# A change to a kernel

A Trainium2 kernel in raw Bass. Each change is traced through the code before it is run; then its result is given, and at the end why.

## The inputs

From the reference program:

~~~python
kernel_name = 'mk_gnn_preln_d2_gnn_r16_6123b6'
~~~

The reference program's inputs, by name, type and shape:

~~~text
x: float32 [3125, 256]
src: int32 [100000]
dst: int32 [100000]
edge_weight: float32 [100000]
L0_gnn_W1: float32 [256, 256]
L0_gnn_b1: float32 [256]
L0_gnn_g1: float32 [256]
L0_gnn_be1: float32 [256]
L0_gnn_W2: float32 [256, 256]
L0_gnn_b2: float32 [256]
L0_gnn_g2: float32 [256]
L0_gnn_be2: float32 [256]
L0_gnn_Wp: float32 [256, 256]
L0_gnn_bp: float32 [256]
L1_gnn_W1: float32 [256, 512]
L1_gnn_attn_l1: float32 [8, 64]
L1_gnn_attn_r1: float32 [8, 64]
L1_gnn_W2: float32 [512, 256]
L1_gnn_attn_l2: float32 [1, 256]
L1_gnn_attn_r2: float32 [1, 256]
~~~

## The kernel

This version passes the check below. Parts that the changes do not touch are left out, as marked.

~~~python
from contextlib import ExitStack
import concourse.bass as bass
from concourse import mybir
F32 = mybir.dt.float32
I32 = mybir.dt.int32
BF16 = mybir.dt.bfloat16
ALU = mybir.AluOpType
ACT = mybir.ActivationFunctionType
AX = mybir.AxisListType.X
P = 128
N = 3125
NB = 25
NP = NB * P
LAST = N - (NB - 1) * P
E = 100000
CH = 256
NC = 391
EP = NC * CH
J = EP // P
EFULL = (P - 1) * J
NS = E // CH + NB
NG = (J + 15) // 16
D = 256
BIG = 1.0e30
EPS = 1e-5
class Eng:
    def __init__(self, sem):
        self.sem, self.n, self.q, self.seen = sem, 0, [], {}
    def need(self, *toks):
        for t in toks:
            if t is None:
                continue
            sem, v = t
            if self.seen.get(id(sem), 0) < v:
                self.seen[id(sem)] = v
                self.q.append(lambda e, sem=sem, v=v: e.wait_ge(sem, v))
    def do(self, f, *toks):
        self.need(*toks)
        self.n += 1
        self.q.append(lambda e: f(e).then_inc(self.sem, 1))
        return self.sem, self.n
    def raw(self, f, *toks):
        self.need(*toks)
        self.q.append(f)
    def replay(self, e):
        for f in self.q:
            f(e)
class Landing:
    def __init__(self, sem):
        self.sem, self.n = sem, 0
    def go(self, eng, f, *toks):
        eng.need(*toks)
        self.n += 16
        eng.q.append(lambda e: f(e).then_inc(self.sem, 16))
        return self.sem, self.n
def program(nc, x, src, dst, ew, w1, b1, g1, be1, w2, b2, g2, be2, wp, bp,
            gw1, al1, ar1, gw2, al2, ar2, out):
    ctx = ExitStack()
    with ctx:
        def sb(name, shape, dt=F32):
            return ctx.enter_context(nc.sbuf_tensor(name, shape, dt))
        def psum(name, shape):
            return ctx.enter_context(nc.psum_tensor(name, shape, F32))
        def sem(name):
            return ctx.enter_context(nc.semaphore(name))
        def dram(name, shape, dt=F32):
            return nc.dram_tensor(name, shape, dt).ap()
        V, T, A, G, S = (Eng(sem(f"s_{n}")) for n in "vtags")
        lands = {}
        def land(name):
            if name not in lands:
                lands[name] = Landing(sem(f"l_{name}"))
            return lands[name]
        t0 = dram("t0", [NP, D])
        t1 = dram("t1", [NP, D])
        t2 = dram("t2", [NP, 2 * D])
        t3 = dram("t3", [NP, D])
# ... lines 78 to 91 left out
        a1 = sb("a1", [P, NB, D])
        xres = sb("xres", [P, NB, D])
# ... lines 94 to 106 left out
        w1s = sb("w1s", [P, 2, D])
        w2s = sb("w2s", [P, 2, D])
        wps = sb("wps", [P, 2, D])
        gw1s = sb("gw1s", [P, 2, 528])
        gw2s = sb("gw2s", [P, 4, 258])
        vec = sb("vec", [P, 7, D])
# ... lines 113 to 127 left out
        exb = sb("exb", [P, 8, 16])
        yt = sb("yt", [P, 2, 512])
        stat = sb("stat", [P, NB, 6])
        mv = sb("mv", [P, NB, 2])
        rstd = sb("rstd", [P, NB])
        nmr = sb("nmr", [P, NB])
        elr = sb("elr", [P, NB, 16])
        den = sb("den", [P, NB, 8])
        sidx = sb("sidx", [P, NB], I32)
        deg = sb("deg", [P, NB])
        acol = sb("acol", [P, 4])
        ct = sb("ct", [8, 2, P + 1])
        cin = sb("cin", [P, 8])
        ps = psum("ps", [P, 8 * 512])
        pbig = [ps[:, 1024 * i:1024 * (i + 1)] for i in range(3)]
        tp = [ps[:, 512 * i:512 * (i + 1)] for i in (4, 5)]
        mp = [ps[:, 512 * i:512 * (i + 1)] for i in (6, 7)]
        def bc(ap, shape):
            return ap.to_broadcast(shape)
        c_i = G.do(lambda e: e.iota(iota[:, :], [[1, P]], base=0, channel_multiplier=0, allow_small_or_imprecise_dtypes=True))
        c_ib = G.do(lambda e: e.iota(iotab[:, :], [[1, P]], base=0, channel_multiplier=0, allow_small_or_imprecise_dtypes=True))
        c_ic = G.do(lambda e: e.iota(ioc[:, :], [[1, 32]], base=0, channel_multiplier=0, allow_small_or_imprecise_dtypes=True))
        c_s = G.do(lambda e: e.iota(sio[:, :], [[P, 4]], base=0, channel_multiplier=1, allow_small_or_imprecise_dtypes=True))
        c_pi = G.do(lambda e: e.iota(pidx[:, :], [[1, 1]], base=0, channel_multiplier=1, allow_small_or_imprecise_dtypes=True))
        c_z = G.do(lambda e: e.memset(ident[:, :], 0.0))
        c_id = G.do(lambda e: e.affine_select(out=ident[:, :], in_=ident[:, :], compare_op=ALU.not_equal, fill=1.0, base=0,
                                              pattern=[[-1, P]], channel_multiplier=1), c_z)
        c_on = G.do(lambda e: e.memset(ones[:, :], 1.0))
        c_zu = G.do(lambda e: e.memset(upper[:, :], 0.0))
        c_up = G.do(lambda e: e.affine_select(out=upper[:, :], in_=upper[:, :], compare_op=ALU.is_ge, fill=1.0, base=0,
                                              pattern=[[-1, P]], channel_multiplier=1), c_zu)
# ... lines 159 to 162 left out
        m3 = V.do(lambda e: e.memset(w_n, 0.0))
        m4 = V.do(lambda e: e.memset(xres[:, NB - 1, :], 0.0))
        def nat(t, d, name, dep):
            lt = None
            for lo, p0, pn in ((0, 0, P - 1), (EFULL, P - 1, 1)):
                n = J if pn > 1 else E - EFULL
                lt = land(name).go(S, lambda e, lo=lo, p0=p0, pn=pn, n=n: e.dma_start(
                    t[p0:p0 + pn, 0:n], d[lo:lo + pn * n].rearrange("(p n) -> p n", n=n)), dep)
            return lt
        d_dst = nat(dst_n, dst, "dst", m1)
        half = 12
        d_x = land("x").go(S, lambda e: e.dma_start(xres[:, 0:half, :], x[0:half * P, :].rearrange("(b p) n -> p b n", p=P)))
# ... lines 175 to 177 left out
        d_x = land("x").go(S, lambda e: e.dma_start(xres[0:LAST, NB - 1, :], x[(NB - 1) * P:N, :]), m4)
# ... lines 179 to 183 left out
        d_edp = land("edp").go(S, lambda e: e.dma_start(edp_d[EP + 1:EP + 2].rearrange("(p n) -> p n", n=1), ends[:, 1:2]), ce)
        for t, d in ((w1s, w1), (w2s, w2), (wps, wp)):
            d_wt = land("wt").go(S, lambda e, t=t, d=d: e.dma_start(t[:, :, :], d.rearrange("(k p) n -> p k n", p=P)))
        land("wt").go(S, lambda e: e.dma_start(gw1s[:, :, 0:512], gw1.rearrange("(k p) n -> p k n", p=P)))
        land("wt").go(S, lambda e: e.dma_start(gw2s[:, :, 0:D], gw2.rearrange("(k p) n -> p k n", p=P)))
        for i, d in enumerate((b1, g1, be1, b2, g2, be2, bp)):
            land("wt").go(S, lambda e, i=i, d=d: e.dma_start(vec[:, i, :], d.rearrange("(o n) -> o n", o=1).to_broadcast([P, D])))
        for i, d in enumerate((al1, ar1)):
            land("wt").go(S, lambda e, i=i, d=d: e.dma_start(
                att1[:, i, :], d.rearrange("h d -> (h d)").rearrange("(o n) -> o n", o=1).to_broadcast([P, 512])))
        for i, d in enumerate((al2, ar2)):
            d_wt = land("wt").go(S, lambda e, i=i, d=d: e.dma_start(att2[:, i, :], d.to_broadcast([P, D])))
        cnt = small[:, 0:NB]
        junk = a3[:, 0:J]
        c0 = V.do(lambda e: e.memset(cnt, 0.0))
        for b in range(1, NB):
            c0 = V.do(lambda e, b=b: e.tensor_scalar(junk, dst_n[:, :], float(P * b), None, ALU.is_lt, ALU.add,
                                                     accum_out=small[:, b:b + 1]), d_dst, c0)
        eb = T.do(lambda e: e.matmul(tp[0][:, 0:NB], ones[:, :], cnt, start=True, stop=True), c0, c_on)
        v = V.do(lambda e: e.tensor_copy(smalli[:, 0:NB], tp[0][:, 0:NB]), eb)
        v = V.do(lambda e: e.tensor_scalar(smalli[:, 32:32 + NB], smalli[:, 0:NB], 8, None, ALU.arith_shift_right), v)
        v = V.do(lambda e: e.tensor_copy(small[:, 32:32 + NB], smalli[:, 32:32 + NB]), v)
        v = V.do(lambda e: e.tensor_tensor(small[:, 64:64 + NB], small[:, 32:32 + NB], ioc[:, 0:NB], ALU.add), v, c_ic)
        cmp = small[:, 128:128 + 96].rearrange("p (k b) -> p k b", k=4)
        v = V.do(lambda e: e.tensor_tensor(cmp, bc(sio[:, :].rearrange("p (k o) -> p k o", o=1), [P, 4, 24]),
                                           bc(small[:, 65:65 + 24].rearrange("p (o b) -> p o b", o=1), [P, 4, 24]),
                                           ALU.is_ge), v, c_s)
        bs = small[:, 256:260]
# ... lines 212 to 219 left out
        for i, (name, d, dep) in enumerate((("rs", es_d, d_es), ("rd", ed_d, d_ed), ("rw", ewt_d, d_ew))):
# ... lines 221 to 234 left out
        n = 0
        banks = tp + mp
        tabs = []
        for f, dep, tab in ((rsf, v_rs, srci), (rdf, v_rd, dl), (a0[:, 2048:3072], rows["rw"], wsl)):
            for j in range(2):
                bk = banks[n % 4]
                for k in range(4):
                    t = T.do(lambda e, f=f, j=j, k=k, bk=bk: e.transpose(
                        bk[:, P * k:P * (k + 1)], f[:, CH * k + j:CH * (k + 1):2], ident[:, :]), dep, c_id, w[n % 4], v)
                w[n % 4] = V.do(lambda e, tab=tab, j=j, bk=bk: e.tensor_copy(tab[:, j, :], bk[:, :]), t)
                tabs.append(w[n % 4])
                n += 1
        v_tab = tabs[-1]
        v_ndl = V.do(lambda e: e.tensor_scalar(ndl[:, :, :], dl[:, :, :], -1.0, None, ALU.mult), v_tab)
        for i, (q, tab) in enumerate(((bs, br), (cs, cr))):
            t = T.do(lambda e, q=q, i=i: e.transpose(banks[i][0:4, 0:P], q, ident[:, :]), v_tab)
            v_reg = V.do(lambda e, i=i, tab=tab: e.tensor_copy(tab[:, :], banks[i][0:4, 0:P]), t)
        def stats(b, ap, *deps):
            s = V.do(lambda e: e.bn_stats(stat[:, b, :], ap), *deps)
            return V.do(lambda e: e.bn_aggr(mv[:, b, :], stat[:, b, :]), s)
        def scales(dep):
            s = V.do(lambda e: e.tensor_scalar(nmr[:, :], mv[:, :, 1], EPS, None, ALU.add), dep)
            s = A.do(lambda e: e.activation(rstd[:, :], nmr[:, :], ACT.Sqrt), s)
            s = V.do(lambda e: e.reciprocal(rstd[:, :], rstd[:, :]), s)
            s = V.do(lambda e: e.tensor_tensor(nmr[:, :], mv[:, :, 0], rstd[:, :], ALU.mult), s)
            return V.do(lambda e: e.tensor_scalar(nmr[:, :], nmr[:, :], -1.0, None, ALU.mult), s)
        def norm(b, o, i, func, *deps):
            return A.do(lambda e: e.activation(o, i, func, bias=nmr[:, b:b + 1], scale=rstd[:, b:b + 1]), *deps)
        GRP = 5
        def store(t, name, b, tok):
            if b % GRP == GRP - 1:
                return land(name).go(S, lambda e: e.dma_start(
                    t[(b - GRP + 1) * P:(b + 1) * P, :].rearrange("(b p) n -> p b n", p=P), a1[:, b - GRP + 1:b + 1, :]), tok)
            return None
        for b in range(NB):
            v = stats(b, xres[:, b, :], d_x)
        v = scales(v)
        for b in range(NB):
            a = norm(b, a1[:, b, :], xres[:, b, :], ACT.Relu, v)
            store(t0, "t0", b, a)
        NR = 6
        ring_free = [None] * 8
        oh_free = [None] * 4
        ps_free = [None] * 3
        ex_free = [None] * 8
        regs = {}
        def block_of(e, s):
            if s % 4 == 0:
                if "b" not in regs:
                    regs["b"] = [e.alloc_register(f"rb{i}") for i in range(4)]
                k = s // P
                e.load(regs["b"], br[k:k + 1, s % P:s % P + 4])
            return e.snap(regs["b"][s % 4], min_val=0, max_val=NB - 1)
        def chunk_of(e, s):
            if s % 4 == 0:
                if "c" not in regs:
                    regs["c"] = [e.alloc_register(f"rc{i}") for i in range(4)]
                k = s // P
                e.load(regs["c"], cr[k:k + 1, s % P:s % P + 4])
            return e.snap(regs["c"][s % 4], min_val=0, max_val=NC - 1)
        def aggregate(name, table, mode, acc, start, side=None):
            F = 512 if mode == "heads" else 256
            W = {"weights": 256, "heads": 520, "one": 257}[mode]
# ... lines 298 to 302 left out
            for s in range(NS):
# ... lines 304 to 349 left out
                def evac(s=s, t=t, pp=pp):
                    def add(e):
                        b = block_of(e, s)
                        d = acc[:, bass.ds(b * W, W)]
                        if mode == "one":
                            d = acc[:, bass.ds(b * W, 256)]
                            return e.tensor_tensor(d, d, pp[:, 0:256], ALU.add)
                        return e.tensor_tensor(d, d, pp[:, 0:W], ALU.add)
                    tok = V.do(add, t, done, v_reg)
                    if mode == "one":
                        def add2(e):
                            b = e.snap(regs["b"][s % 4], min_val=0, max_val=NB - 1)
                            d = acc[:, bass.ds(b * W + 256, 1)]
                            return e.tensor_tensor(d, d, pp[:, 512:513], ALU.add)
                        tok = V.do(add2)
                    ps_free[s % 3] = tok
                    return tok
                pend.append(evac)
                if side is not None:
                    side(s)
            for f in pend:
                done = f()
            return done
        dn = [0]
        tfree, mfree, yfree = [None, None], [None, None], [None, None]
        def dense(inp, K, ws, Nc, dep, extra=0):
            i = dn[0] % 2
            dn[0] += 1
            for k in range(K):
                t = T.do(lambda e, k=k: e.transpose(tp[i][:, P * k:P * (k + 1)], inp[:, P * k:P * (k + 1)], ident[:, :]),
                         dep, c_id, tfree[i])
            c = A.do(lambda e: e.activation(yt[:, i, 0:P * K], tp[i][:, 0:P * K], ACT.Copy), t, yfree[i])
            tfree[i] = c
            for k in range(K):
                t = T.do(lambda e, k=k: e.matmul(mp[i][:, 0:Nc], yt[:, i, P * k:P * (k + 1)], ws[:, k, 0:Nc],
                                                 start=(k == 0), stop=(k == K - 1)), c, d_wt, mfree[i])
            if extra:
                for k in range(K):
                    t = T.do(lambda e, k=k: e.matmul(pbig[i][:, 0:extra], yt[:, i, P * k:P * (k + 1)], ws[:, k, Nc:Nc + extra],
                                                     start=(k == 0), stop=(k == K - 1)))
            yfree[i] = t
            return i, t
        a1f = a1[:, :, :].rearrange("p b n -> p (b n)")
        hb = a0[:, 6400:12800].rearrange("p (b n) -> p b n", n=D)
        lo = a0[:, 0:J]
        hi = a0[:, 800:800 + J]
        dti = a0[:, 1600:1600 + J].bitcast(I32)
        ohl = a0[:, 2400:2400 + 2 * 1024].bitcast(BF16).rearrange("p (u j d) -> p u j d", u=2, j=16)
        ohh = a0[:, 5000:5000 + 2 * 256].bitcast(BF16).rearrange("p (u j d) -> p u j d", u=2, j=16)
        hst = {"free": [None, None], "t": None}
        def bits():
            v = V.do(lambda e: e.tensor_scalar(dti, dst_n[:, :], 127, None, ALU.bitwise_and), v_reg)
            v = V.do(lambda e: e.tensor_copy(lo, dti), v)
            v = V.do(lambda e: e.tensor_scalar(dti, dst_n[:, :], 7, None, ALU.arith_shift_right), v)
            hst["v"] = V.do(lambda e: e.tensor_copy(hi, dti), v)
        def histogram(s):
            if s % 8 != 4 or s // 8 >= 49:
                return
            g = s // 8
            j0, jn = 16 * g, min(16, J - 16 * g)
            u = g % 2
            v1 = V.do(lambda e: e.tensor_tensor(ohl[:, u, 0:jn, :], bc(iotab[:, :].rearrange("p (o d) -> p o d", o=1), [P, jn, P]),
                                                bc(lo[:, j0:j0 + jn].rearrange("p (j o) -> p j o", o=1), [P, jn, P]), ALU.is_equal),
                      c_ib, hst["v"], hst["free"][u])
            v2 = V.do(lambda e: e.tensor_tensor(ohh[:, u, 0:jn, 0:NB], bc(iotab[:, 0:NB].rearrange("p (o d) -> p o d", o=1), [P, jn, NB]),
                                                bc(hi[:, j0:j0 + jn].rearrange("p (j o) -> p j o", o=1), [P, jn, NB]), ALU.is_equal))
            for i in range(jn):
                t = T.do(lambda e, i=i: e.matmul(mp[0][:, 0:NB], ohl[:, u, i, :], ohh[:, u, i, 0:NB],
                                                 start=(j0 + i == 0), stop=(j0 + i == J - 1)), v2)
            hst["free"][u] = hst["t"] = t
        bits()
        d_t0 = land("t0").sem, land("t0").n
        tok = aggregate("l0", t0, "weights", a1f, d_t0, histogram)
        v = V.do(lambda e: e.tensor_copy(deg[:, :], mp[0][:, 0:NB]), hst["t"])
        t = T.do(lambda e: e.matmul(tp[0][:, 0:NB], ones[:, :], deg[:, :], start=True, stop=True), v)
        t = T.do(lambda e: e.matmul(tp[1][:, 0:NB], upper[:, :], deg[:, :], start=True, stop=True), c_up)
        v = V.do(lambda e: e.tensor_copy(small[:, 0:NB], tp[0][:, 0:NB]), t)
        v = V.do(lambda e: e.tensor_tensor_scan(small[:, 32:32 + NB], ones[:, 0:NB], small[:, 0:NB], 0.0, ALU.mult, ALU.add), v)
        v = V.do(lambda e: e.tensor_tensor(small[:, 64:64 + NB], small[:, 32:32 + NB], small[:, 0:NB], ALU.subtract), v)
        v = V.do(lambda e: e.tensor_tensor(small[:, 64:64 + NB], small[:, 64:64 + NB], tp[1][:, 0:NB], ALU.add), v)
        v = V.do(lambda e: e.tensor_scalar(small[:, 96:96 + NB], deg[:, :], 0.0, 1.0e6, ALU.is_equal, ALU.mult), v)
        v = V.do(lambda e: e.tensor_tensor(small[:, 64:64 + NB], small[:, 64:64 + NB], small[:, 96:96 + NB], ALU.add), v)
        v_sidx = V.do(lambda e: e.tensor_copy(sidx[:, :], small[:, 64:64 + NB]), v)
        tfree[0] = tfree[1] = mfree[0] = v_sidx
        def conv_dense(tok, ws, ib, last):
            for b in range(NB):
                i, t = dense(a1[:, b, :], 2, ws, D, tok)
                v = V.do(lambda e, i=i, b=b: e.tensor_tensor(hb[:, b, :], mp[i][:, 0:D], vec[:, ib, :], ALU.add), t)
                mfree[i] = v
                v = stats(b, hb[:, b, :], v)
            v = scales(v)
            toks = []
            for b in range(NB):
                a = norm(b, hb[:, b, :], hb[:, b, :], ACT.Identity, v)
                g = V.do(lambda e, b=b: e.tensor_tensor(hb[:, b, :], hb[:, b, :], vec[:, ib + 1, :], ALU.mult), a)
                toks.append(V.do(lambda e, b=b: e.tensor_tensor(hb[:, b, :], hb[:, b, :], vec[:, ib + 2, :], ALU.add), g))
            outs = []
            for b in range(NB):
                outs.append(A.do(lambda e, b=b: e.activation(a1[:, b, :], hb[:, b, :], ACT.Gelu), toks[b]))
                if last is not None:
                    store(last, "t1", b, outs[-1])
            return outs
        conv_dense(tok, w1s, 0, t1)
        d_t1 = land("t1").sem, land("t1").n
        dpn = a0[:, 0:J].bitcast(I32)
        dnn = a0[:, 800:800 + J].bitcast(I32)
        def flags():
            land("dp").go(S, lambda e: e.dma_start(dpn, edp_d[0:EP].rearrange("(p n) -> p n", n=J)), d_edp, tok)
            l = land("dp").go(S, lambda e: e.dma_start(dnn, edp_d[2:EP + 2].rearrange("(p n) -> p n", n=J)), d_edp, tok)
            V.do(lambda e: e.tensor_tensor(nh[:, :], dst_n[:, :], dpn, ALU.is_equal), l)
            v = V.do(lambda e: e.tensor_tensor(negt[:, :], dst_n[:, :], dnn, ALU.is_equal))
            V.do(lambda e: e.tensor_scalar(negh[:, :], nh[:, :], BIG, -BIG, ALU.mult, ALU.add), v)
            v = V.do(lambda e: e.tensor_scalar(negt[:, :], negt[:, :], BIG, -BIG, ALU.mult, ALU.add), v)
            for i, q in enumerate((nh, negh, negt)):
                v2 = V.do(lambda e, i=i, q=q: e.tensor_reduce(acol[:, i:i + 1], q[:, :], AX, ALU.min), v)
            return v2
        v_fl = flags()
        z = V.do(lambda e: e.memset(a3[:, :], 0.0), tok)
        land("hz").go(S, lambda e: e.dma_start(h_d.rearrange("e h -> (e h)").rearrange("(p n) -> p n", p=P), a3[:, 0:J * 8]), z)
        d_hz = land("hz").go(S, lambda e: e.dma_start(h2_d.rearrange("e h -> (e h)").rearrange("(p n) -> p n", p=P), a3[:, 0:J]), z)
# ... lines 470 to 480 left out
        v_fold = f
# ... lines 482 to 498 left out
        tfree[0] = tfree[1] = ps_free[2] = v
# ... lines 500 to 503 left out
        def one_hots(s):
            if s % 8 != 4 or s // 8 >= NG:
                return
            g = s // 8
            jn = min(16, J - 16 * g)
            u = g % 2
            l = land(f"ob{u}").go(S, lambda e: e.dma_start(obb[:, u, 0:jn * P], trlo_d[16 * g:16 * g + jn, :].rearrange("j e -> (j e)").rearrange(
                "(o n) -> o n", o=1).to_broadcast([P, jn * P])), d_tr, otf["b"][u])
            v = V.do(lambda e: e.tensor_scalar(obo[:, u, 0:jn * P], obb[:, u, 0:jn * P], pidx[:, :], None, ALU.is_equal), l, c_pi, otf["o"][u])
            otf["b"][u] = v
            v = V.do(lambda e: e.tensor_tensor(obh[:, u, 0:jn, :], bc(iotab[:, 0:NB].rearrange("p (o d) -> p o d", o=1), [P, jn, NB]),
                                               bc(shi[:, 16 * g:16 * g + jn].rearrange("p (j o) -> p j o", o=1), [P, jn, NB]), ALU.is_equal), v_shi)
            land(f"oo{u}").go(S, lambda e: e.dma_start(ot_d[:, 2048 * g:2048 * g + jn * P], obo[:, u, 0:jn * P]), v)
            otf["o"][u] = land(f"oo{u}").go(S, lambda e: e.dma_start(hm_d[:, 400 * g:400 * g + jn * NB], obh[:, u, 0:jn, :].rearrange("p j d -> p (j d)")), v)
        tok = aggregate("l1", t1, "weights", a1f, d_t1, one_hots)
        S.need(*otf["o"])
        V.need(*otf["o"])
        A.need(*otf["o"])
        outs = conv_dense(tok, w2s, 3, None)
        for b in range(NB):
            i, t = dense(a1[:, b, :], 2, wps, D, outs[b])
            v = V.do(lambda e, i=i, b=b: e.tensor_tensor(hb[:, b, :], mp[i][:, 0:D], vec[:, 6, :], ALU.add), t)
            mfree[i] = v
            v = V.do(lambda e, b=b: e.tensor_tensor(xres[:, b, :], xres[:, b, :], hb[:, b, :], ALU.add), v)
            v = stats(b, xres[:, b, :], v)
        v = scales(v)
        stage = a3[:, 0:2048].rearrange("p (u n) -> p u n", n=512)
        sfree = [None] * 4
        for b in range(NB):
            a = norm(b, a1[:, b, :], xres[:, b, :], ACT.Relu, v)
            i, t = dense(a1[:, b, :], 2, gw1s, 512, a, 16)
            T.need(v_fold)
            u = b % 4
            c = V.do(lambda e, i=i, u=u: e.tensor_copy(stage[:, u, :], mp[i][:, :]), t, sfree[u])
            c = V.do(lambda e, i=i, b=b: e.tensor_copy(elr[:, b, :], pbig[i][:, 0:16]))
            mfree[i] = c
            sfree[u] = land(f"st{u}").go(S, lambda e, b=b, u=u: e.dma_start(t2[b * P:(b + 1) * P, :], stage[:, u, :]), c)
        d_el = land("el").go(S, lambda e: e.dma_start(el_d.rearrange("(b p) h -> p b h", p=P), elr[:, :, 0:8]), c)
        t2_ready = list(sfree)
        for u in range(4):
            ring_free[u] = sfree[u]
        V.need(*sfree)
        S.need(*sfree)
        t2_land = c
        def carry(lcol, acolumn, H, op0, op1, init, back, dep):
            t = T.do(lambda e: e.transpose(tp[0][0:H, 0:P], lcol, ident[:, :]), dep)
            t = T.do(lambda e: e.transpose(tp[1][0:H, 0:P], bc(acolumn, [P, H]), ident[:, :]), v_fl)
            v = V.do(lambda e: e.tensor_copy(ct[0:H, 0, 0:P], tp[1][0:H, 0:P]), t)
            v = V.do(lambda e: e.memset(ct[0:H, 1, :], init), v)
            if not back:
                v = V.do(lambda e: e.tensor_tensor_scan(ct[0:H, 1, 1:P + 1], ct[0:H, 0, 0:P], tp[0][0:H, 0:P], init, op0, op1), v)
                c = ct[0:H, 1, 0:P]
            else:
# ... lines 557 to 560 left out
            return V.do(lambda e: e.tensor_copy(cin[:, 0:H], tp[0][:, 256:256 + H]), t)
        def scan(H, o, i, f, ac, op0, op1, init, back, dep):
            st = -1 if back else 1
            v = dep
# ... lines 565 to 575 left out
        def lookup(H, elv, el_sb, groups, dep):
            el = el_sb.rearrange("p b h -> p h b")
            W = H * NB
# ... lines 579 to 585 left out
            NU = 4
# ... lines 587 to 608 left out
            def group(g):
                jn = min(16, J - 16 * g)
                u = g % NU
                land(f"ot{u}").go(S, lambda e: e.dma_start(ot[:, u, 0:jn * P], ot_d[:, 2048 * g:2048 * g + jn * P]), of[u])
                l = land(f"ot{u}").go(S, lambda e: e.dma_start(hm[:, u, 0:jn, :].rearrange("p j d -> p (j d)"), hm_d[:, 400 * g:400 * g + jn * NB]))
                for q in range(0, jn, per):
                    part(g, u, q, min(per, jn - q), l)
            for g in range(groups):
                group(g)
            return tf[0], tf[1]
        def attention(H, eld, elsem, el_sb, er_sb, hd, exd_flat, dep, groups, look):
            elv = a0[:, 0:J * H].rearrange("p (j h) -> p j h", h=H)
            erv = a0[:, 6400:6400 + J * H].rearrange("p (j h) -> p j h", h=H)
            fv = a1f[:, 0:J * H].rearrange("p (j h) -> p j h", h=H)
            mvv = a3[:, 0:J * H].rearrange("p (j h) -> p j h", h=H)
            flat = [q for q in (a0[:, 0:J * H], a0[:, 6400:6400 + J * H], a1f[:, 0:J * H], a3[:, 0:J * H])]
            for b in range(NB):
                d = land(f"sc{H}").go(G, lambda e, b=b: e.indirect_dma_start(
                    out=hd, out_offset=bass.IndirectOffsetOnAxis(ap=sidx[:, b:b + 1], axis=0), in_=er_sb(b), in_offset=None,
                    bounds_check=EP - 1, oob_is_err=False), dep, v_sidx, d_hz)
            l = land(f"hl{H}").go(S, lambda e: e.dma_start(flat[1], hd.rearrange("e h -> (e h)").rearrange("(p n) -> p n", p=P)), d)
            toks = lookup(H, elv, el_sb, groups, look)
            g = None
            for j in range(16 * groups, J):
                g = land(f"eg{H}").go(G, lambda e, j=j: e.indirect_dma_start(
                    out=elv[:, j, :], out_offset=None, in_=eld,
                    in_offset=bass.IndirectOffsetOnAxis(ap=src_n[:, j:j + 1], axis=0)), elsem)
            V.need(*toks, l)
            v = scan(H, mvv, erv, nh, acol[:, 0:1], ALU.mult, ALU.add, 0.0, False, toks[0])
            v = scan(H, fv, elv, negh, acol[:, 1:2], ALU.add, ALU.max, -BIG, False, (V.need(g), v)[1])
            v = scan(H, erv, fv, negt, acol[:, 2:3], ALU.add, ALU.max, -BIG, True, v)
            v = V.do(lambda e: e.tensor_tensor(flat[1], flat[1], flat[3], ALU.add), v)
            v = V.do(lambda e: e.scalar_tensor_tensor(out=flat[1], in0=flat[1], scalar=0.2, in1=flat[1], op0=ALU.mult, op1=ALU.max), v)
            v = V.do(lambda e: e.tensor_tensor(flat[0], flat[0], flat[3], ALU.add), v)
            v = V.do(lambda e: e.scalar_tensor_tensor(out=flat[0], in0=flat[0], scalar=0.2, in1=flat[0], op0=ALU.mult, op1=ALU.max), v)
            v = V.do(lambda e: e.tensor_tensor(flat[0], flat[0], flat[1], ALU.subtract), v)
            a = A.do(lambda e: e.activation(flat[2], flat[0], ACT.Exp), v)
            return land(f"exs{H}").go(S, lambda e: e.dma_start(exd_flat, flat[2]), a), a
        S.need(c)
        d_ex, a = attention(8, el_d, d_el, elr[:, :, 0:8], lambda b: elr[:, b, 8:16], h_d,
                            ex_d.rearrange("c p f -> (c p f)").rearrange("(p n) -> p n", p=P), c, 35, t2_land)
        acc1 = a0[:, :]
        z = V.do(lambda e: e.memset(acc1, 0.0), a)
        G.need(a, *t2_ready)
        ps_free[:] = [mfree[0], mfree[1], None]
        tok = aggregate("g1", t2, "heads", acc1, d_ex)
        a13 = acc1.rearrange("p (b w) -> p b w", w=520)
        v = V.do(lambda e: e.tensor_scalar(den[:, :, :], a13[:, :, 512:520], 1e-30, None, ALU.max), tok)
        v = V.do(lambda e: e.reciprocal(den[:, :, :], den[:, :, :]), v)
        etmp = a3[:, 0:4096].rearrange("p (u n) -> p u n", n=512)
        v0 = v
        for b in range(NB):
            u = 2 * (b % 4)
            blk = a13[:, b, 0:512].rearrange("p (h d) -> p h d", h=8)
            v = V.do(lambda e, b=b, blk=blk: e.tensor_tensor(blk, blk, bc(den[:, b, :].rearrange("p (h o) -> p h o", o=1), [P, 8, 64]), ALU.mult), v0)
            v = V.do(lambda e, b=b, u=u: e.tensor_scalar(etmp[:, u, :], a13[:, b, 0:512], 0.0, None, ALU.min), v)
            a = A.do(lambda e, u=u: e.activation(etmp[:, u + 1, :], etmp[:, u, :], ACT.Exp), v)
            v = V.do(lambda e, b=b: e.tensor_scalar(a13[:, b, 0:512], a13[:, b, 0:512], 0.0, -1.0, ALU.max, ALU.add), v)
            v = V.do(lambda e, b=b, u=u: e.tensor_tensor(a13[:, b, 0:512], a13[:, b, 0:512], etmp[:, u + 1, :], ALU.add), a, v)
            i, t = dense(a13[:, b, 0:512], 4, gw2s, D, v, 2)
            c = V.do(lambda e, i=i, b=b: e.tensor_copy(a1[:, b, :], mp[i][:, 0:D]), t)
            c = V.do(lambda e, i=i, b=b: e.tensor_copy(elr[:, b, 0:2], pbig[i][:, 0:2]))
            mfree[i] = c
            store(t3, "t3", b, c)
        d_t3 = land("t3").sem, land("t3").n
        d_el2 = land("el2").go(S, lambda e: e.dma_start(el2_d.rearrange("(b p) h -> p b h", p=P), elr[:, :, 0:1], allow_slow_non_contiguous=True), c)
        V.need(d_t3)
        G.need(c)
        d_ex2, a = attention(1, el2_d, d_el2, elr[:, :, 0:1], lambda b: elr[:, b, 1:2], h2_d,
                             ex2_d.rearrange("c p f -> (c p f)").rearrange("(p n) -> p n", p=P), c, NG, d_t3)
        acc2 = a0[:, 0:NB * 257]
        z = V.do(lambda e: e.memset(acc2, 0.0), a)
        G.need(a)
        ps_free[:] = [mfree[0], mfree[1], None]
        S.need(d_t3)
        G.need(d_t3)
        tok = aggregate("g2", t3, "one", acc2, d_ex2)
        a23 = acc2.rearrange("p (b w) -> p b w", w=257)
        v = V.do(lambda e: e.tensor_scalar(deg[:, :], a23[:, :, 256], 1e-30, None, ALU.max), tok)
        v = V.do(lambda e: e.reciprocal(deg[:, :], deg[:, :]), v)
        v0 = v
        for b in range(NB):
            v = V.do(lambda e, b=b: e.scalar_tensor_tensor(out=a1[:, b, :], in0=a23[:, b, 0:D], scalar=deg[:, b:b + 1], in1=xres[:, b, :],
                                                           op0=ALU.mult, op1=ALU.add), v0)
            if b < NB - 1 and b % 6 == 5:
                land("out").go(S, lambda e, b=b: e.dma_start(out[(b - 5) * P:(b + 1) * P, :].rearrange("(b p) n -> p b n", p=P),
                                                             a1[:, b - 5:b + 1, :]), v)
        fin = land("out").go(S, lambda e: e.dma_start(out[(NB - 1) * P:N, :], a1[0:LAST, NB - 1, :]), v)
        S.need(fin)
        block = ctx.enter_context(nc.Block())
        @block.sync
        def _(e):
            S.replay(e)
        @block.gpsimd
        def _(e):
            G.replay(e)
        @block.scalar
        def _(e):
            A.replay(e)
        @block.vector
        def _(e):
            V.replay(e)
        @block.tensor
        def _(e):
            T.replay(e)
_INS = ["x", "src", "dst", "edge_weight", "L0_gnn_W1", "L0_gnn_b1", "L0_gnn_g1", "L0_gnn_be1", "L0_gnn_W2", "L0_gnn_b2",
        "L0_gnn_g2", "L0_gnn_be2", "L0_gnn_Wp", "L0_gnn_bp", "L1_gnn_W1", "L1_gnn_attn_l1", "L1_gnn_attn_r1", "L1_gnn_W2",
        "L1_gnn_attn_l2", "L1_gnn_attn_r2"]
_OUTS = [((N, D), "float32")]
def kernel(**inputs):
# ... lines 719 to 724 left out
    for name in _INS:
        a = _np.ascontiguousarray(inputs[name])
        arrays[f"in_{name}_dram"] = a
        args.append(nc.dram_tensor(f"in_{name}_dram", a.shape, _mybir.dt.from_np(a.dtype), kind="ExternalInput").ap())
    for i, (shape, dtype) in enumerate(_OUTS):
        dt = _mybir.dt.from_np(_np.dtype(dtype))
        args.append(nc.dram_tensor(f"out_{i}_dram", shape, dt, kind="ExternalOutput").ap())
# ... lines 732 to 736 left out
~~~

## The check

Each version is built for the chip and then run in the instruction-level simulator with its race detector on. The run must end, and the outputs must be finite and agree with the reference within bounds. A version can fail by a data race, a semaphore race, a deadlock, NaN or inf, wrong values, a read of memory that it has not written, or a refusal by the build. The simulator fills memory that was never written with NaN and refuses most reads of bytes that still belong to an earlier tile.

## Change 1, to the kernel above

~~~diff
--- before.py
+++ after.py
@@ -131,6 +131,8 @@
         mv = sb("mv", [P, NB, 2])
         rstd = sb("rstd", [P, NB])
         nmr = sb("nmr", [P, NB])
+        nmu = sb("nmu", [P, NB])
+        mhalf = sb("mhalf", [P, 1])
         elr = sb("elr", [P, NB, 16])
         den = sb("den", [P, NB, 8])
         sidx = sb("sidx", [P, NB], I32)
@@ -149,6 +151,7 @@
         c_ic = G.do(lambda e: e.iota(ioc[:, :], [[1, 32]], base=0, channel_multiplier=0, allow_small_or_imprecise_dtypes=True))
         c_s = G.do(lambda e: e.iota(sio[:, :], [[P, 4]], base=0, channel_multiplier=1, allow_small_or_imprecise_dtypes=True))
         c_pi = G.do(lambda e: e.iota(pidx[:, :], [[1, 1]], base=0, channel_multiplier=1, allow_small_or_imprecise_dtypes=True))
+        c_mh = G.do(lambda e: e.memset(mhalf[:, :], -0.5))
         c_z = G.do(lambda e: e.memset(ident[:, :], 0.0))
         c_id = G.do(lambda e: e.affine_select(out=ident[:, :], in_=ident[:, :], compare_op=ALU.not_equal, fill=1.0, base=0,
                                               pattern=[[-1, P]], channel_multiplier=1), c_z)
@@ -193,6 +196,34 @@
                 att1[:, i, :], d.rearrange("h d -> (h d)").rearrange("(o n) -> o n", o=1).to_broadcast([P, 512])))
         for i, d in enumerate((al2, ar2)):
             d_wt = land("wt").go(S, lambda e, i=i, d=d: e.dma_start(att2[:, i, :], d.to_broadcast([P, D])))
+        def stats(b, ap, *deps):
+            s = V.do(lambda e: e.bn_stats(stat[:, b, :], ap), *deps)
+            return V.do(lambda e: e.bn_aggr(mv[:, b, :], stat[:, b, :]), s)
+        def norm(b, o, i, func, *deps):
+            return A.do(lambda e: e.activation(o, i, func, bias=nmr[:, b:b + 1], scale=rstd[:, b:b + 1]), *deps)
+        def scale(b, dep):
+            g = G.do(lambda e: e.tensor_scalar(rstd[:, b:b + 1], mv[:, b, 1:2], EPS, None, ALU.add), dep)
+            G.do(lambda e: e.tensor_scalar(nmu[:, b:b + 1], mv[:, b, 0:1], -1.0, None, ALU.mult))
+            g = G.do(lambda e: e.tensor_tensor(rstd[:, b:b + 1], rstd[:, b:b + 1], mhalf[:, :], ALU.pow), g, c_mh)
+            return G.do(lambda e: e.tensor_tensor(nmr[:, b:b + 1], nmu[:, b:b + 1], rstd[:, b:b + 1], ALU.mult), g)
+        def pipeline(*stages):
+            for i in range(NB + max(lag for lag, _ in stages)):
+                for lag, f in sorted(stages, key=lambda st: -st[0]):
+                    if 0 <= i - lag < NB:
+                        f(i - lag)
+        GRP = 5
+        def store(t, name, b, tok):
+            if b % GRP == GRP - 1:
+                return land(name).go(S, lambda e: e.dma_start(
+                    t[(b - GRP + 1) * P:(b + 1) * P, :].rearrange("(b p) n -> p b n", p=P), a1[:, b - GRP + 1:b + 1, :]), tok)
+            return None
+        K0 = {}
+        def first_stats(b):
+            K0[b] = scale(b, stats(b, xres[:, b, :], d_x))
+        def first_norm(b):
+            K0["a"] = norm(b, a1[:, b, :], xres[:, b, :], ACT.Relu, K0[b])
+            store(t0, "t0", b, K0["a"])
+        pipeline((0, first_stats), (2, first_norm))
         cnt = small[:, 0:NB]
         junk = a3[:, 0:J]
         c0 = V.do(lambda e: e.memset(cnt, 0.0))
@@ -249,29 +280,6 @@
         for i, (q, tab) in enumerate(((bs, br), (cs, cr))):
             t = T.do(lambda e, q=q, i=i: e.transpose(banks[i][0:4, 0:P], q, ident[:, :]), v_tab)
             v_reg = V.do(lambda e, i=i, tab=tab: e.tensor_copy(tab[:, :], banks[i][0:4, 0:P]), t)
-        def stats(b, ap, *deps):
-            s = V.do(lambda e: e.bn_stats(stat[:, b, :], ap), *deps)
-            return V.do(lambda e: e.bn_aggr(mv[:, b, :], stat[:, b, :]), s)
-        def scales(dep):
-            s = V.do(lambda e: e.tensor_scalar(nmr[:, :], mv[:, :, 1], EPS, None, ALU.add), dep)
-            s = A.do(lambda e: e.activation(rstd[:, :], nmr[:, :], ACT.Sqrt), s)
-            s = V.do(lambda e: e.reciprocal(rstd[:, :], rstd[:, :]), s)
-            s = V.do(lambda e: e.tensor_tensor(nmr[:, :], mv[:, :, 0], rstd[:, :], ALU.mult), s)
-            return V.do(lambda e: e.tensor_scalar(nmr[:, :], nmr[:, :], -1.0, None, ALU.mult), s)
-        def norm(b, o, i, func, *deps):
-            return A.do(lambda e: e.activation(o, i, func, bias=nmr[:, b:b + 1], scale=rstd[:, b:b + 1]), *deps)
-        GRP = 5
-        def store(t, name, b, tok):
-            if b % GRP == GRP - 1:
-                return land(name).go(S, lambda e: e.dma_start(
-                    t[(b - GRP + 1) * P:(b + 1) * P, :].rearrange("(b p) n -> p b n", p=P), a1[:, b - GRP + 1:b + 1, :]), tok)
-            return None
-        for b in range(NB):
-            v = stats(b, xres[:, b, :], d_x)
-        v = scales(v)
-        for b in range(NB):
-            a = norm(b, a1[:, b, :], xres[:, b, :], ACT.Relu, v)
-            store(t0, "t0", b, a)
         NR = 6
         ring_free = [None] * 8
         oh_free = [None] * 4
@@ -371,24 +379,27 @@
                 done = f()
             return done
         dn = [0]
-        tfree, mfree, yfree = [None, None], [None, None], [None, None]
-        def dense(inp, K, ws, Nc, dep, extra=0):
+        tfree, yfree = [None, None], [None, None]
+        pfree = [None] * 8
+        def bank(i):
+            return ps[:, 512 * i:512 * (i + 1)]
+        def dense(inp, K, ws, Nc, dep, pb, extra=0, shift=0.0):
             i = dn[0] % 2
             dn[0] += 1
             for k in range(K):
                 t = T.do(lambda e, k=k: e.transpose(tp[i][:, P * k:P * (k + 1)], inp[:, P * k:P * (k + 1)], ident[:, :]),
                          dep, c_id, tfree[i])
-            c = A.do(lambda e: e.activation(yt[:, i, 0:P * K], tp[i][:, 0:P * K], ACT.Copy), t, yfree[i])
+            c = A.do(lambda e: e.activation(yt[:, i, 0:P * K], tp[i][:, 0:P * K], ACT.Copy, bias=shift), t, yfree[i])
             tfree[i] = c
             for k in range(K):
-                t = T.do(lambda e, k=k: e.matmul(mp[i][:, 0:Nc], yt[:, i, P * k:P * (k + 1)], ws[:, k, 0:Nc],
-                                                 start=(k == 0), stop=(k == K - 1)), c, d_wt, mfree[i])
+                t = T.do(lambda e, k=k: e.matmul(bank(pb)[:, 0:Nc], yt[:, i, P * k:P * (k + 1)], ws[:, k, 0:Nc],
+                                                 start=(k == 0), stop=(k == K - 1)), c, d_wt, pfree[pb])
             if extra:
                 for k in range(K):
-                    t = T.do(lambda e, k=k: e.matmul(pbig[i][:, 0:extra], yt[:, i, P * k:P * (k + 1)], ws[:, k, Nc:Nc + extra],
-                                                     start=(k == 0), stop=(k == K - 1)))
+                    t = T.do(lambda e, k=k: e.matmul(bank(1)[:, 0:extra], yt[:, i, P * k:P * (k + 1)], ws[:, k, Nc:Nc + extra],
+                                                     start=(k == 0), stop=(k == K - 1)), pfree[1])
             yfree[i] = t
-            return i, t
+            return t
         a1f = a1[:, :, :].rearrange("p b n -> p (b n)")
         hb = a0[:, 6400:12800].rearrange("p (b n) -> p b n", n=D)
         lo = a0[:, 0:J]
@@ -403,6 +414,9 @@
             v = V.do(lambda e: e.tensor_scalar(dti, dst_n[:, :], 7, None, ALU.arith_shift_right), v)
             hst["v"] = V.do(lambda e: e.tensor_copy(hi, dti), v)
         def histogram(s):
+            if s % 8 == 0 and s // 8 < NB:
+                b = s // 8
+                hst["x"] = V.do(lambda e: e.tensor_tensor(xres[:, b, :], xres[:, b, :], vec[:, 6, :], ALU.add), K0["a"], d_wt)
             if s % 8 != 4 or s // 8 >= 49:
                 return
             g = s // 8
@@ -420,6 +434,7 @@
         bits()
         d_t0 = land("t0").sem, land("t0").n
         tok = aggregate("l0", t0, "weights", a1f, d_t0, histogram)
+        v_xb = hst["x"]
         v = V.do(lambda e: e.tensor_copy(deg[:, :], mp[0][:, 0:NB]), hst["t"])
         t = T.do(lambda e: e.matmul(tp[0][:, 0:NB], ones[:, :], deg[:, :], start=True, stop=True), v)
         t = T.do(lambda e: e.matmul(tp[1][:, 0:NB], upper[:, :], deg[:, :], start=True, stop=True), c_up)
@@ -430,26 +445,24 @@
         v = V.do(lambda e: e.tensor_scalar(small[:, 96:96 + NB], deg[:, :], 0.0, 1.0e6, ALU.is_equal, ALU.mult), v)
         v = V.do(lambda e: e.tensor_tensor(small[:, 64:64 + NB], small[:, 64:64 + NB], small[:, 96:96 + NB], ALU.add), v)
         v_sidx = V.do(lambda e: e.tensor_copy(sidx[:, :], small[:, 64:64 + NB]), v)
-        tfree[0] = tfree[1] = mfree[0] = v_sidx
-        def conv_dense(tok, ws, ib, last):
-            for b in range(NB):
-                i, t = dense(a1[:, b, :], 2, ws, D, tok)
-                v = V.do(lambda e, i=i, b=b: e.tensor_tensor(hb[:, b, :], mp[i][:, 0:D], vec[:, ib, :], ALU.add), t)
-                mfree[i] = v
-                v = stats(b, hb[:, b, :], v)
-            v = scales(v)
-            toks = []
-            for b in range(NB):
-                a = norm(b, hb[:, b, :], hb[:, b, :], ACT.Identity, v)
-                g = V.do(lambda e, b=b: e.tensor_tensor(hb[:, b, :], hb[:, b, :], vec[:, ib + 1, :], ALU.mult), a)
-                toks.append(V.do(lambda e, b=b: e.tensor_tensor(hb[:, b, :], hb[:, b, :], vec[:, ib + 2, :], ALU.add), g))
-            outs = []
-            for b in range(NB):
-                outs.append(A.do(lambda e, b=b: e.activation(a1[:, b, :], hb[:, b, :], ACT.Gelu), toks[b]))
+        tfree[0] = tfree[1] = pfree[6] = v_sidx
+        def conv_stages(tok, ws, ib, last, R):
+            def product(b):
+                R["p", b] = dense(a1[:, b, :], 2, ws, D, tok, 6 + b % 2)
+            def bias(b):
+                v = V.do(lambda e: e.tensor_tensor(hb[:, b, :], bank(6 + b % 2)[:, 0:D], vec[:, ib, :], ALU.add), R["p", b])
+                pfree[6 + b % 2] = v
+                R["s", b] = scale(b, stats(b, hb[:, b, :], v))
+            def gelu(b):
+                v = V.do(lambda e: e.scalar_tensor_tensor(out=hb[:, b, :], in0=hb[:, b, :], scalar=nmu[:, b:b + 1], in1=vec[:, ib + 1, :],
+                                                          op0=ALU.add, op1=ALU.mult), R["s", b])
+                v = V.do(lambda e: e.scalar_tensor_tensor(out=hb[:, b, :], in0=hb[:, b, :], scalar=rstd[:, b:b + 1], in1=vec[:, ib + 2, :],
+                                                          op0=ALU.mult, op1=ALU.add), v)
+                R["g", b] = A.do(lambda e: e.activation(a1[:, b, :], hb[:, b, :], ACT.Gelu), v)
                 if last is not None:
-                    store(last, "t1", b, outs[-1])
-            return outs
-        conv_dense(tok, w1s, 0, t1)
+                    store(last, "t1", b, R["g", b])
+            return (0, product), (1, bias), (3, gelu)
+        pipeline(*conv_stages(tok, w1s, 0, t1, {}))
         d_t1 = land("t1").sem, land("t1").n
         dpn = a0[:, 0:J].bitcast(I32)
         dnn = a0[:, 800:800 + J].bitcast(I32)
@@ -515,29 +528,32 @@
                                                bc(shi[:, 16 * g:16 * g + jn].rearrange("p (j o) -> p j o", o=1), [P, jn, NB]), ALU.is_equal), v_shi)
             land(f"oo{u}").go(S, lambda e: e.dma_start(ot_d[:, 2048 * g:2048 * g + jn * P], obo[:, u, 0:jn * P]), v)
             otf["o"][u] = land(f"oo{u}").go(S, lambda e: e.dma_start(hm_d[:, 400 * g:400 * g + jn * NB], obh[:, u, 0:jn, :].rearrange("p j d -> p (j d)")), v)
+        T.need(v_fold)
         tok = aggregate("l1", t1, "weights", a1f, d_t1, one_hots)
         S.need(*otf["o"])
         V.need(*otf["o"])
         A.need(*otf["o"])
-        outs = conv_dense(tok, w2s, 3, None)
-        for b in range(NB):
-            i, t = dense(a1[:, b, :], 2, wps, D, outs[b])
-            v = V.do(lambda e, i=i, b=b: e.tensor_tensor(hb[:, b, :], mp[i][:, 0:D], vec[:, 6, :], ALU.add), t)
-            mfree[i] = v
-            v = V.do(lambda e, b=b: e.tensor_tensor(xres[:, b, :], xres[:, b, :], hb[:, b, :], ALU.add), v)
-            v = stats(b, xres[:, b, :], v)
-        v = scales(v)
+        R = {}
         stage = a3[:, 0:2048].rearrange("p (u n) -> p u n", n=512)
         sfree = [None] * 4
-        for b in range(NB):
-            a = norm(b, a1[:, b, :], xres[:, b, :], ACT.Relu, v)
-            i, t = dense(a1[:, b, :], 2, gw1s, 512, a, 16)
-            T.need(v_fold)
+        def project(b):
+            R["w", b] = dense(a1[:, b, :], 2, wps, D, R["g", b], 0)
+        def residual(b):
+            v = V.do(lambda e: e.tensor_tensor(xres[:, b, :], xres[:, b, :], bank(0)[:, 0:D], ALU.add), R["w", b], v_xb)
+            pfree[0] = v
+            R["n", b] = scale(b, stats(b, xres[:, b, :], v))
+        def features(b):
+            a = norm(b, a1[:, b, :], xres[:, b, :], ACT.Relu, R["n", b])
+            R["f", b] = dense(a1[:, b, :], 2, gw1s, 512, a, 2 + b % 2, 16)
+        def keep_features(b):
+            t = R["f", b]
             u = b % 4
-            c = V.do(lambda e, i=i, u=u: e.tensor_copy(stage[:, u, :], mp[i][:, :]), t, sfree[u])
-            c = V.do(lambda e, i=i, b=b: e.tensor_copy(elr[:, b, :], pbig[i][:, 0:16]))
-            mfree[i] = c
-            sfree[u] = land(f"st{u}").go(S, lambda e, b=b, u=u: e.dma_start(t2[b * P:(b + 1) * P, :], stage[:, u, :]), c)
+            c = A.do(lambda e: e.activation(stage[:, u, :], bank(2 + b % 2), ACT.Copy), t, sfree[u])
+            R["e"] = V.do(lambda e: e.tensor_copy(elr[:, b, :], bank(1)[:, 0:16]), t)
+            pfree[2 + b % 2], pfree[1] = c, R["e"]
+            sfree[u] = land(f"st{u}").go(S, lambda e: e.dma_start(t2[b * P:(b + 1) * P, :], stage[:, u, :]), c)
+        pipeline(*conv_stages(tok, w2s, 3, None, R), (4, project), (5, residual), (7, features), (8, keep_features))
+        c = R["e"]
         d_el = land("el").go(S, lambda e: e.dma_start(el_d.rearrange("(b p) h -> p b h", p=P), elr[:, :, 0:8]), c)
         t2_ready = list(sfree)
         for u in range(4):
@@ -650,26 +666,33 @@
         acc1 = a0[:, :]
         z = V.do(lambda e: e.memset(acc1, 0.0), a)
         G.need(a, *t2_ready)
-        ps_free[:] = [mfree[0], mfree[1], None]
         tok = aggregate("g1", t2, "heads", acc1, d_ex)
         a13 = acc1.rearrange("p (b w) -> p b w", w=520)
         v = V.do(lambda e: e.tensor_scalar(den[:, :, :], a13[:, :, 512:520], 1e-30, None, ALU.max), tok)
         v = V.do(lambda e: e.reciprocal(den[:, :, :], den[:, :, :]), v)
         etmp = a3[:, 0:4096].rearrange("p (u n) -> p u n", n=512)
         v0 = v
-        for b in range(NB):
+        R = {}
+        def elu(b):
             u = 2 * (b % 4)
-            blk = a13[:, b, 0:512].rearrange("p (h d) -> p h d", h=8)
-            v = V.do(lambda e, b=b, blk=blk: e.tensor_tensor(blk, blk, bc(den[:, b, :].rearrange("p (h o) -> p h o", o=1), [P, 8, 64]), ALU.mult), v0)
-            v = V.do(lambda e, b=b, u=u: e.tensor_scalar(etmp[:, u, :], a13[:, b, 0:512], 0.0, None, ALU.min), v)
-            a = A.do(lambda e, u=u: e.activation(etmp[:, u + 1, :], etmp[:, u, :], ACT.Exp), v)
-            v = V.do(lambda e, b=b: e.tensor_scalar(a13[:, b, 0:512], a13[:, b, 0:512], 0.0, -1.0, ALU.max, ALU.add), v)
-            v = V.do(lambda e, b=b, u=u: e.tensor_tensor(a13[:, b, 0:512], a13[:, b, 0:512], etmp[:, u + 1, :], ALU.add), a, v)
-            i, t = dense(a13[:, b, 0:512], 4, gw2s, D, v, 2)
-            c = V.do(lambda e, i=i, b=b: e.tensor_copy(a1[:, b, :], mp[i][:, 0:D]), t)
-            c = V.do(lambda e, i=i, b=b: e.tensor_copy(elr[:, b, 0:2], pbig[i][:, 0:2]))
-            mfree[i] = c
-            store(t3, "t3", b, c)
+            full = a13[:, b, 0:512]
+            blk = full.rearrange("p (h d) -> p h d", h=8)
+            v = V.do(lambda e: e.tensor_tensor(blk, blk, bc(den[:, b, :].rearrange("p (h o) -> p h o", o=1), [P, 8, 64]), ALU.mult), v0)
+            v = V.do(lambda e: e.tensor_scalar(etmp[:, u, :], full, 0.0, None, ALU.min), v)
+            R["x", b] = A.do(lambda e: e.activation(etmp[:, u + 1, :], etmp[:, u, :], ACT.Exp), v)
+        def product2(b):
+            u = 2 * (b % 4)
+            full = a13[:, b, 0:512]
+            v = V.do(lambda e: e.scalar_tensor_tensor(out=full, in0=full, scalar=0.0, in1=etmp[:, u + 1, :], op0=ALU.max, op1=ALU.add), R["x", b])
+            R["p", b] = dense(full, 4, gw2s, D, v, 6 + b % 2, 2, -1.0)
+        def keep2(b):
+            t = R["p", b]
+            a = A.do(lambda e: e.activation(a1[:, b, :], bank(6 + b % 2)[:, 0:D], ACT.Copy), t)
+            R["c"] = V.do(lambda e: e.tensor_copy(elr[:, b, 0:2], bank(1)[:, 0:2]), t)
+            pfree[6 + b % 2], pfree[1] = a, R["c"]
+            store(t3, "t3", b, a)
+        pipeline((0, elu), (1, product2), (2, keep2))
+        c = R["c"]
         d_t3 = land("t3").sem, land("t3").n
         d_el2 = land("el2").go(S, lambda e: e.dma_start(el2_d.rearrange("(b p) h -> p b h", p=P), elr[:, :, 0:1], allow_slow_non_contiguous=True), c)
         V.need(d_t3)
@@ -679,7 +702,6 @@
         acc2 = a0[:, 0:NB * 257]
         z = V.do(lambda e: e.memset(acc2, 0.0), a)
         G.need(a)
-        ps_free[:] = [mfree[0], mfree[1], None]
         S.need(d_t3)
         G.need(d_t3)
         tok = aggregate("g2", t3, "one", acc2, d_ex2)
~~~

### Trace

1. Hunks in order.
- `nmu` [P, NB] and `mhalf` [P, 1] are added in SBUF (104 bytes per partition).
- `c_mh` memsets `mhalf` on G.
- `stats`, `norm`, `store` move up. `scales` becomes a per-block `scale` on G (`rstd`, `nmu`, `nmr`). `pipeline` is new, and the first normalisation runs before the edge counting.
- `dense` takes a PSUM bank `pb`, writes its extra columns to bank 1, gains `shift`; `pfree[8]` replaces `mfree`.
- `histogram` adds `vec[:, 6, :]` into `xres`.
- `conv_dense` becomes `conv_stages`. `T.need(v_fold)` moves before aggregate l1. The project, residual and features stages use banks 0, 1, 2, 3, 6, 7, with transposes in 4, 5.
- The second product becomes `elu`/`product2`/`keep2`, and both `ps_free[:]` resets go.

2. `scale(b, dep)`: the first G op waits for `bn_aggr` and writes `rstd[:, b]`; the second writes `nmu`. The third raises `rstd` to the power `mhalf`, waiting on the first and `c_mh`; the fourth waits on the third. Is `nmu` complete when the fourth reads it? The third's token is G's count n, and `nmu` is n-1. The only later increments come from ops behind that wait, so count n needs `nmu` too. The Trainium skill's warning that Pool instructions are no barrier between cores is answered by these waits. All operands are [P, 1] in SBUF, so GpSimd's ban on PSUM is respected. The skill does not say whether GpSimd accepts `ALU.pow`; a small build risk remains. The value is (var + EPS)^-0.5, and `nmr` = -mean·rstd, as before.

3. First pipeline: iteration 0 runs stats(0), iteration 2 runs norm(0) then stats(2), iteration 26 runs norm(24). Norm waits for `K0[b]`, G's fourth op. `stats` waits `d_x`, the last x count, which includes the tail load behind memset `m4`. Stores fire at b = 4, 9, 14, 19, 24. S waits on A, A on G, G on V, V on x loads issued earlier: no cycle among the printed waits. `a1` is now written earlier than before; the setup lines between are partly left out (212-219, 221-234), and the printed ones use `a0`, `a3`, `small`.

4. Histogram: s = 0, 8, ..., 192 gives b = 0..24, within NS = 390 + 25 = 415. Could the add overtake a norm still reading `xres`? It waits on `K0["a"]`, A's last norm, and on `d_wt` for `vec`. The sum xres + bp + product equals the old one, and `v_xb` is awaited in `residual`.

5. Conv arithmetic: `(hb + nmu) * g`, then `* rstd + be`, equals the old normalise, multiply, add. `ib` 0 and 3 select b, g, be correctly. Both pointer scalars come from G, covered by `R["s", b]`; the second op waits on the first.

6. Reuse of `mv`, `rstd`, `nmu`, column b, in conv 2: `bias(b)` runs at b+1, `gelu(b)` at b+3, `residual(b)` at b+5. `gelu` waited for G's fourth op, so V's second `bn_aggr` cannot overwrite `mv` under G. The second G `scale` waits on V's `bn_aggr`, whose count includes the gelu reads. From layer to layer V has also waited on G, or on A behind G.

7. PSUM in conv 2, iteration 10: keep_features(2), features(3), residual(5), project(6), gelu(7), bias(9), product(10).
- Bank 6 for product(10): the last reader is bias(8), in iteration 9; `pfree[6]` holds it.
- Bank 0 for project(6): residual(5) runs first in the same iteration.
- Features(3) uses bank 3, whose reader was keep_features(1) on A in iteration 9. Bank 1 was read by keep_features(2) on V; the extra matmuls name `pfree[1]`.
Initial `None` entries: aggregate l1 used `pbig`, banks 0-5. T's transposes wait on `tok`, V's final evacuation, ahead of all those writes. For conv 1, bank 7 lies behind `tfree = v_sidx`.
The last trip, iteration 32, runs only keep_features(24).

8. Buffers: Gelu overwrites `a1[b]` after V waited on `R["p", b]`, so the transposes have read it. The norm in `features` follows `R["n", b]`, behind V's wait on `R["w", b]`. `tp` and `yt` alternate with `tfree` and `yfree`. Every dependency points to an earlier trace position, so the in-order queues cannot form a cycle. Moving `T.need(v_fold)` forward names a token produced earlier. `stage` slots are written by A after `sfree[u]`, and A stands behind V through `t`.

9. After keep_features, `c` is V's elr copy, whereas banks 2 and 3 are last read by A: b = 24 uses bank 2. `lookup` receives `look = t2_land = c`. Can T write bank 2 while A still reads? `lookup` and `part` are partly left out, so their banks are not shown. `S.need(*sfree)` stands before the `ot` loads, and each `sfree` store waited on A's copy; the part calls receive `l` from those loads. V also has `V.need(*sfree)`. On the printed path the group matmuls come after A. The second lookup gets `d_t3`, which stands behind A's `keep2` copies.

10. Removed `ps_free` resets: g1 starts with older V tokens. Are banks 0-3 free? The gathers wait `G.need(a, *t2_ready)`, and the weights wait `d_ex`, behind the exponent that follows all scans. T's products consume these, so features reads are past; aggregate itself is partly left out. For g2, `G.need(a)` and `d_t3` do the same. A leftover `mfree` in an unseen line cannot be checked.

11. Second product: `max(x, 0) + exp(min(x, 0))`, with -1 applied by `bias=shift` in the transposed copy; ScalarE computes func(scale·in + bias), so Copy gives the ELU for main and extra columns alike. `etmp` has four pairs: elu(4) reuses pair 0 after product2(0) has read it on V and waited on A. Bank 1 is read by keep2(0) in iteration 2 ahead of product2(1). A writes `a1[b]`, the store waits on A, and `V.need(d_t3)` protects the later scan. Late binding does no harm: the closures hold function locals, and `R` is read only while tracing.

12. No printed fault survives. The riskiest new access is A's read of banks 2 and 3 outside the token `c`, closed by `S.need(*sfree)` before the lookup loads. Residual risk lies in `ALU.pow` on GpSimd and in unseen lines. The forecast is that the version passes.

Verdict before the run: it passes the check (chance of passing: 77 in 100).

### Result

The version failed with a data race.

~~~text
RaceCondition: Single-core race (core 0)
READ(elr) without proper synchronization with prior op WRITE(elr) which is DVE instruction #4917, but this READ is only synchronized with DVE instructions through #4916.
Prior Instruction I-43699 : DVE TensorCopy wait:S[s_t]>=6577 out=[dt.float32@elr_set+384:[[400, 128], [1, 2]]] in=[dt.float32@ps_set+512:[[4096, 128], [1, 2]]]  update:S[s_v]++1
Current Instruction I-43701 : DVE TensorCopy wait:S[l_t3]>=80 out=[dt.bfloat16@tbl_set:[[600, 128], [1, 25]]] in=[dt.float32@elr_set:[[400, 128], [16, 25]]]  update:S[s_v]++1
~~~

## Trying a fix

The message names two VectorE copies: #4917 writes `elr` at offset 384, block 24's two columns (24·16), from PSUM column 512, bank 1. That is `keep2(24)`. It waits for `s_t` >= 6577. The reader, likely in `lookup`, copies `elr` column 0 for 25 blocks after only `l_t3` >= 80, five stores of 16. Formerly `store` waited for `c`, the `elr` copy; the change's `store(t3, "t3", b, a)` waits for ScalarE's copy. The last store therefore proves the products and VectorE's #4916, `product2(24)`, but not #4917. Queue order does not complete that write. VectorE must wait for `c` before the second lookup. `V.need(d_t3)` is the place: `look` and the stores keep their tokens. The first lookup already receives `c`; `d_el2` and the scatters name it too.

~~~diff
--- before.py
+++ after.py
@@ -696,5 +696,5 @@
         d_t3 = land("t3").sem, land("t3").n
         d_el2 = land("el2").go(S, lambda e: e.dma_start(el2_d.rearrange("(b p) h -> p b h", p=P), elr[:, :, 0:1], allow_slow_non_contiguous=True), c)
-        V.need(d_t3)
+        V.need(d_t3, c)
         G.need(c)
         d_ex2, a = attention(1, el2_d, d_el2, elr[:, :, 0:1], lambda b: elr[:, b, 1:2], h2_d,
~~~

VectorE now waits on its own count for `keep2(24)` before anything in the second attention, so the table copy sees all 25 blocks of `elr`. The token was issued earlier and depends on nothing later, so no deadlock, space or PSUM use is added. The simulator had passed the first attention and both changed dense pipelines. What remains is the second attention and aggregate g2, whose `ps_free` reset is gone and whose lines are partly left out. Chance of passing: 86 in 100.

The patched version passed the check.

The run confirms that one added wait on `c` is enough in the simulator; the patched version was not run on a chip. The patch cures the fault and gives up no part of the change. Making the t3 stores wait for `c` as well as `a` would also do, with more order. "both changed dense pipelines": three `pipeline` calls use `dense`. "What remains" also includes the final division and output stores. That the reader is in `lookup` is a marked guess, since the copying line is among the lines left out.

## Why change 1 failed

The rule that decides the case: program order on VectorE does not make a read after a write safe. The message shows it, and the Trainium skill's page on VectorE says that its DRAIN does not do so either. Before the change, the landing of the t3 stores carried the `elr` copy with it, so waiting for `d_t3` supplied the missing completion.

On a chip (not run), the ordering is missing there too, but ScalarE's copy starts from the same `t` and the store's DMA, about 2 µs, precedes the read, so a stale value is unlikely; whether it ever appears is unclear.

The trace in hindsight. Step 9 is where the fault was missed. Its sentence "The second lookup gets `d_t3`, which stands behind A's `keep2` copies" is true, but the step tests that token only for PSUM banks. It was never asked whether `d_t3` still covered `elr`, the other output of `keep2`, still written on V.

The printed code pointed to a read of `elr` there: `attention` receives `elr[:, :, 0:1]` as `el_sb` and `d_t3` as its last argument, and `lookup` opens with `el = el_sb.rearrange(...)`. `V.need(d_t3)` named no V token.

Step 11 closed `V.need(d_t3)` for `a1` alone, which holds, but did not ask about `elr`. Step 12's "No printed fault survives" is therefore false. Its doubt about `ALU.pow` on GpSimd did not come about: the patched version, which keeps that operation, passed. Step 1 also gives banks 6 and 7 to the project, residual and features stages; in the printed code `product` and `bias` use them.

To carry over. When the wait of a store or any other instruction moves from one token to another, list every buffer that later accesses protected through that instruction's completion, and check each against the new chain, a reader on the writer's own engine included.
